# A change to a kernel

A Trainium2 kernel in raw Bass. Each change is traced through the code before it is run; then its result is given, and at the end why.

## The inputs

From the reference program:

~~~python
kernel_name = 'mk_adaln_d1_jaxref_r8_98c7db'
~~~

The reference program's inputs, by name, type and shape:

~~~text
L0_attn_x: float32 [4, 512, 128]
L0_attn_w_q: float32 [128, 128]
L0_attn_w_k: float32 [128, 128]
L0_attn_w_v: float32 [128, 128]
L0_attn_g_q: float32 [8]
L0_attn_g_k: float32 [8]
L0_attn_w_o: float32 [128, 128]
L0_attn_b_o: float32 [128]
L0_attn_gamma: float32 [128]
L0_attn_beta: float32 [128]
L0_ffn_Ws: float32 [128, 8]
L0_ffn_bs: float32 [8]
L0_ffn_Wg: float32 [8, 128, 344]
L0_ffn_Wu: float32 [8, 128, 344]
L0_ffn_Wd: float32 [8, 344, 128]
L0_c: float32 [4, 128]
L0_wmod: float32 [128, 768]
~~~

## The kernel

This version passes the check below. Parts that the changes do not touch are left out, as marked.

~~~python
from contextlib import ExitStack
import concourse.bass as bass
from concourse import mybir
ALU = mybir.AluOpType
ACT = mybir.ActivationFunctionType
AX_X = mybir.AxisListType.X
F32 = mybir.dt.float32
F32R = mybir.dt.float32r
I32 = mybir.dt.int32
U32 = mybir.dt.uint32
P = 128
HEADS = 16
QUADS = 4
LANES = 4
THRESHOLD = 0.27
SHARPNESS = 15.0
LN_EPS = 1e-5
NORM_EPS = 1e-12
RSQRT_MAGIC = 0x5F3759DF
def adaln_block(nc, x, w_q, w_k, w_v, g_q, g_k, w_o, b_o, gamma, beta, Ws, bs, Wg, Wu, Wd, c, wmod, out):
    B, T, D = x.shape
    HD = D // HEADS
    TT = T // P
    E, _, F = Wg.shape
    FC = -(-F // P)
    FLAST = F - (FC - 1) * P
    NT = B * TT
    STEPS = QUADS * TT
    assert D == P and HD == 8 and T == TT * P and LANES * QUADS == HEADS and TT == 4
    ctx = ExitStack()
    with ctx:
        def sb(name, shape, dt=F32):
            return ctx.enter_context(nc.sbuf_tensor(name, shape, dt))
        def sem(name):
            return ctx.enter_context(nc.semaphore(name))
# ... lines 36 to 38 left out
        sg = tanh[:, 2, :, 0:F]
        hid = tanh[:, 3, :, 0:FC * P]
        ident = sb("ident", [P, P])
# ... lines 42 to 56 left out
        mod = sb("mod", [P, B, 6, D])
        mtmp = sb("mtmp", [P, 2, D])
        gab = sb("gab", [P, B, D])
        wgh = sb("wgh", [P, E, F], F32R)
        wgl = sb("wgl", [P, E, F], F32R)
        wuh = sb("wuh", [P, E, F], F32R)
        wul = sb("wul", [P, E, F], F32R)
        wdh = sb("wdh", [P, E, FC, D], F32R)
        wdl = sb("wdl", [P, E, FC, D], F32R)
        wraw = sb("wraw", [P, 2, FC * D])
        iota8 = sb("iota8", [P, E])
        xin = sb("xin", [P, B, TT, D])
        x1 = xin
        h2T = sb("h2T", [P, TT, D])
        h2h = sb("h2h", [P, NT, P], F32R)
        h2l = sb("h2l", [P, NT, P], F32R)
        lg = sb("lg", [P, NT, E])
        st = sb("st", [P, TT, 6])
        mv = sb("mv", [P, TT, 2])
        ve = sb("ve", [P, TT])
        rstd = sb("rstd", [P, TT])
# ... lines 78 to 82 left out
        sq = sb("sq", [P, 2, TT, D])
# ... lines 84 to 87 left out
        ex = sb("ex", [P, 2, TT, HEADS, 2, 2, HD])
# ... lines 89 to 93 left out
        gvz = sb("gvz", [P, TT, QUADS, LANES, 32])
        QA = sb("QA", [P, QUADS, TT * P], F32R)
        KA = sb("KA", [P, QUADS, TT * P], F32R)
        GQT = sb("GQT", [P, TT * P])
# ... lines 98 to 102 left out
        ve2 = sb("ve2", [P, TT])
        rstd2 = sb("rstd2", [P, TT])
        h2 = sb("h2", [P, TT, D])
        topi = sb("topi", [P, NT, 8], U32)
        free = sq[:].rearrange("p a t d -> p (a t d)")
        top = free[:, 0:NT * 8].rearrange("p (t k) -> p t k", k=8)
        topf = free[:, NT * 8:NT * 16].rearrange("p (t k) -> p t k", k=8)
        wts = free[:, NT * 16:NT * 24].rearrange("p (t k) -> p t k", k=8)
        oh = free[:, NT * 24:NT * 40].rearrange("p (a t k) -> p a t k", a=2, k=8)
        w12 = free[:, NT * 40:NT * 42].rearrange("p (a t) -> p a t", a=2)
        dl = free[:, NT * 42:NT * 43]
        th = free[:, NT * 43:NT * 44]
        ytmp = sb("ytmp", [P, D])
        hTh = QA[:, 0:2, 0:FC * P].rearrange("p a (k q) -> p a k q", k=FC)
        hTl = KA[:, 0:2, 0:FC * P].rearrange("p a (k q) -> p a k q", k=FC)
        S = ctx.enter_context(nc.psum_tensor("S", [P, 2, 2, 512], F32))
        AV = ctx.enter_context(nc.psum_tensor("AV", [P, 512], F32))
        R = ctx.enter_context(nc.psum_tensor("R", [P, 3, 512], F32))
        s_c, s_wm, s_wqkv, s_small, s_bo = sem("s_c"), sem("s_wm"), sem("s_wqkv"), sem("s_small"), sem("s_bo")
# ... lines 122 to 124 left out
        out_stored = sem("out_stored")
# ... lines 126 to 152 left out
        ring_full = sem("ring_full")
        ring_free = sem("ring_free")
        operand_ready = sem("operand_ready")
        scores_ready = sem("scores_ready")
        tanh_ready = sem("tanh_ready")
# ... lines 158 to 161 left out
        rstd2_ready = sem("rstd2_ready")
        xh2_ready = sem("xh2_ready")
        h2_ready = sem("h2_ready")
        h2l_ready = sem("h2l_ready")
        split_ready = sem("split_ready")
        wsplit = sem("wsplit")
        wlo = sem("wlo")
        dl_ready = sem("dl_ready")
        th_ready = sem("th_ready")
        gu_ready = sem("gu_ready")
        silu_ready = sem("silu_ready")
        hid_ready = sem("hid_ready")
        hidT_ps = sem("hidT_ps")
        hTh_ready = sem("hTh_ready")
        hTl_ready = sem("hTl_ready")
        down_done = sem("down_done")
        y_ready = sem("y_ready")
        yo_ready = sem("yo_ready")
        xs = x.rearrange("b (p t) d -> p b t d", t=TT)
        outs = out.rearrange("b (p t) d -> p b t d", t=TT)
        NW = 2 * E
        def copies(a, u):
# ... lines 184 to 186 left out
        USE = {}
        order = []
        def use(*key):
            USE[key] = len(order)
            order.append(key)
# ... lines 192 to 226 left out
        def _(sp):
            sp.dma_start(wm[:], wmod).then_inc(s_wm, 16)
            sp.dma_start(xin[:, 0], xs[:, 0]).then_inc(s_x[0], 16)
            sp.dma_start(wqk[:, 0], w_q).then_inc(s_wqkv, 16)
            sp.dma_start(wqk[:, 1], w_k).then_inc(s_wqkv, 16)
            sp.dma_start(wv[:], w_v).then_inc(s_wqkv, 16)
            for lane in range(LANES):
                src = w_o.rearrange("(i j d) n -> j i d n", i=QUADS, j=LANES)[lane]
                for i in range(QUADS):
                    r0 = 32 * lane + HD * i
                    sp.dma_start(wo[r0:r0 + HD, :], src[i]).then_inc(s_wo, 16)
            for b in range(1, B):
                sp.dma_start(xin[:, b], xs[:, b]).then_inc(s_x[b], 16)
            sp.dma_start(bo[:], b_o.partition_broadcast(P)).then_inc(s_bo, 16)
            sp.wait_ge(consts_ready, 1)
            for n in range(3 * E):
                if n >= 2:
                    sp.wait_ge(wlo, n - 1)
                if n < NW:
                    W = Wg if n < E else Wu
                    sp.dma_start(wraw[:, n % 2, 0:F], W[n % E]).then_inc(s_raw[n % 2], 16)
                else:
                    e = n - NW
                    sp.dma_start(wraw[:, n % 2, 0:(FC - 1) * D],
                                 Wd[e, 0:(FC - 1) * P].rearrange("(k p) d -> p k d", p=P)).then_inc(s_raw[n % 2], 16)
                    sp.dma_start(wraw[0:FLAST, n % 2, (FC - 1) * D:FC * D],
                                 Wd[e, (FC - 1) * P:F]).then_inc(s_raw[n % 2], 16)
            for t in range(NT):
                sp.wait_ge(yo_ready, t + 1)
                sp.dma_start(outs[:, t // TT, t % TT], x1[:, t // TT, t % TT]).then_inc(out_stored, 16)
            sp.wait_ge(out_stored, 16 * NT)
        @block.gpsimd
        def _(pool):
            g = nc.gpsimd
            chain = [0]
            def link(ins):
                chain[0] += 1
                ins.then_inc(pool_chain, 1)
                pool.wait_ge(pool_chain, chain[0])
            link(g.memset(ident[:], 0.0))
            g.affine_select(out=ident[:], in_=ident[:], compare_op=ALU.not_equal, fill=1.0, base=0,
                            pattern=[[-1, P]], channel_multiplier=1).then_inc(ident_ready, 1)
            g.memset(mhalf[:], -0.5)
            g.memset(gvz[:], 0.0)
            g.memset(wraw[:], 0.0)
            g.memset(tanh_bias[:], -THRESHOLD * SHARPNESS)
            g.memset(ones[:], 1.0)
            g.iota(iota8[:], [[1, E]], base=0, channel_multiplier=0,
                   allow_small_or_imprecise_dtypes=True).then_inc(consts_ready, 1)
            pool.wait_ge(s_wqkv, 48)
            g.tensor_copy(wvp[:].rearrange("p (j i d) -> p i j d", j=LANES, i=QUADS),
                          wv[:].rearrange("p (i j d) -> p i j d", i=QUADS, j=LANES)).then_inc(wvp_ready, 1)
            def power(dst, src, ready, n):
                pool.wait_ge(ready, n)
                return g.tensor_tensor(dst, src, mhalf[:], ALU.pow)
            def weights(n):
                pool.wait_ge(wsplit, n + 1)
                if n < NW:
                    hi, lo = ((wgh, wgl), (wuh, wul))[n // E]
                    e = n % E
                    g.tensor_tensor(lo[:, e], wraw[:, n % 2, 0:F], hi[:, e].bitcast(F32),
                                    ALU.subtract).then_inc(wlo, 1)
                else:
                    e = n - NW
                    g.tensor_tensor(wdl[:, e].rearrange("p k d -> p (k d)"), wraw[:, n % 2],
                                    wdh[:, e].rearrange("p k d -> p (k d)").bitcast(F32),
                                    ALU.subtract).then_inc(wlo, 1)
# ... lines 294 to 343 left out
            def residual(b):
                if b >= 1:
                    pool.wait_ge(var2_ready, b)
                g.tensor_tensor(xb[:], xin[:, b], gab[:, b].unsqueeze(1).to_broadcast([P, TT, D]),
                                ALU.add).then_inc(xb_ready, 1)
            def modulate(b):
                pool.wait_ge(xh2_ready, b + 1)
                link(g.tensor_tensor(h2[:], h2[:], mod[:, b, 4].unsqueeze(1).to_broadcast([P, TT, D]), ALU.mult))
                g.tensor_tensor(h2[:], h2[:], mod[:, b, 3].unsqueeze(1).to_broadcast([P, TT, D]),
                                ALU.add).then_inc(h2_ready, 1)
            def h2_lo(b):
                pool.wait_ge(split_ready, b + 1)
                g.tensor_tensor(h2l[:, TT * b:TT * (b + 1)], h2T[:],
                                h2h[:, TT * b:TT * (b + 1)].bitcast(F32), ALU.subtract).then_inc(h2l_ready, 1)
            def norm2(b):
                power(rstd2[:], ve2[:], var2_ready, b + 1).then_inc(rstd2_ready, 1)
            pool.wait_ge(mod_ready, 1)
            pool.wait_ge(s_bo, 16)
            for b in range(B):
                g.tensor_tensor(gab[:, b], mod[:, b, 2], bo[:], ALU.mult).then_inc(gab_ready, 1)
            pool.wait_ge(s_small, 16 * 6)
            pool.wait_ge(gab_ready, B)
            norms(0)
            squares(0)
# ... lines 368 to 374 left out
            for b in range(B):
# ... lines 376 to 388 left out
                for _ in range(3 * E // B):
                    weights(n)
                    n += 1
                if b >= 1:
                    h2_lo(b - 1)
                if more:
                    gated(b + 1)
                    for i in range(QUADS - 1):
# ... lines 397 to 401 left out
            residual(B - 1)
            norm2(B - 1)
            modulate(B - 1)
            h2_lo(B - 1)
        @block.scalar
        def _(act):
            a = nc.scalar
            with nc.allow_non_contiguous_dma(reason="small transposed and column loads"):
                act.dma_start(cT[:], c.rearrange("b d -> d b")).then_inc(s_c, 16)
                act.dma_start(gam[:], gamma.rearrange("(d a) -> d a", a=1)).then_inc(s_small, 16)
                act.dma_start(bet[:], beta.rearrange("(d a) -> d a", a=1)).then_inc(s_small, 16)
            act.dma_start(gqk[:, 0], g_q.partition_broadcast(P)).then_inc(s_small, 16)
            act.dma_start(gqk[:, 1], g_k.partition_broadcast(P)).then_inc(s_small, 16)
            act.dma_start(ws[:], Ws).then_inc(s_small, 16)
            act.dma_start(bsb[:], bs.partition_broadcast(P)).then_inc(s_small, 16)
            act.wait_ge(s_c, 16)
            a.activation(siluc[:], cT[:], ACT.Silu).then_inc(silu_c_ready, 1)
            def gates(b):
                act.wait_ge(dots_ready, b + 1)
                if b >= 1:
                    act.wait_ge(gate_ready, b)
                a.activation(gt[:], dots[:], ACT.Tanh, scale=0.5).then_inc(gt_ready, 1)
            gates(0)
            act.wait_ge(consts_ready, 1)
            for b in range(B):
                for s in range(STEPS):
                    for pr in range(2):
                        n = 2 * (STEPS * b + s) + pr
                        act.wait_ge(scores_ready, n + 1)
                        if n >= 4:
                            act.wait_ge(av_done, (n - 4) // 2 + 1)
                        a.activation(tanh[:, n % 4], S[:, pr], ACT.Tanh, bias=tanh_bias[:, 0:1],
                                     scale=SHARPNESS).then_inc(tanh_ready, 1)
                    if s == 11 and b + 1 < B:
                        gates(b + 1)
            act.wait_ge(dl_ready, 1)
            a.activation(th, dl, ACT.Tanh, scale=0.5).then_inc(th_ready, 1)
            for n in range(NT * E):
                act.wait_ge(gu_ready, n + 1)
                if n >= 2:
                    act.wait_ge(hid_ready, n - 1)
                a.activation(sg[:, n % 2], S[:, n % 2, 0, 0:F], ACT.Silu).then_inc(silu_ready, 1)
        @block.vector
        def _(dve):
            v = nc.vector
            chain = [0]
            def link(ins):
                chain[0] += 1
                ins.then_inc(dve_chain, 1)
                dve.wait_ge(dve_chain, chain[0])
            def full(*key):
                dve.wait_ge(ring_full, USE[key] + 1)
                return R[:, USE[key] % 3]
            dve.wait_ge(silu_c_ready, 1)
# ... lines 456 to 482 left out
            def normalize(dst, src, mv, rstd, ready, n):
                dve.wait_ge(ready, n)
                for tt in range(TT):
                    last = v.tensor_scalar(dst[:, tt], src[:, tt], mv[:, tt, 0:1], rstd[:, tt:tt + 1],
                                           ALU.subtract, ALU.mult)
                return last
# ... lines 489 to 563 left out
            def fuse(b):
# ... lines 565 to 567 left out
                dve.wait_ge(ring_free, USE[("csum", b)] + 1)
                v.scalar_tensor_tensor(fT[:], AV[:], Cs[:, 0:1], GQT[:], ALU.add, ALU.mult).then_inc(fused_ready, 1)
            def post_x1(b):
                r = full("wo", b)
                dve.wait_ge(xb_ready, b + 1)
                v.tensor_tensor(x1[:, b], r[:].rearrange("p (t d) -> p t d", t=TT),
                                mod[:, b, 2].unsqueeze(1).to_broadcast([P, TT, D]), ALU.mult).then_inc(ring_free, 1)
                dve.wait_ge(ring_free, USE[("wo", b)] + 1)
                link(v.tensor_tensor(x1[:, b], x1[:, b], xb[:], ALU.add))
                stats(x1[:, b], st2, mv2, ve2, var2_ready)
            def post_norm(b):
                if b >= 1:
                    dve.wait_ge(ring_full, USE[("h2T", b - 1)] + 1)
                normalize(h2, x1[:, b], mv2, rstd2, rstd2_ready, b + 1).then_inc(xh2_ready, 1)
            def post_h2(b):
                r = full("h2T", b)
                if b >= 1:
                    dve.wait_ge(h2l_ready, b)
                v.tensor_copy(h2T[:].rearrange("p t d -> p (t d)"), r[:]).then_inc(ring_free, 1)
                dve.wait_ge(ring_free, USE[("h2T", b)] + 1)
                v.tensor_copy(h2h[:, TT * b:TT * (b + 1)], h2T[:]).then_inc(split_ready, 1)
                r = full("logit", b)
                v.tensor_tensor(lg[:, TT * b:TT * (b + 1)], r[:, 0:TT * E].rearrange("p (t e) -> p t e", e=E),
                                bsb[:].unsqueeze(1).to_broadcast([P, TT, E]), ALU.add).then_inc(ring_free, 1)
            def weights(n):
                dve.wait_ge(s_raw[n % 2], raw_count(n))
                if n < NW:
                    hi = (wgh, wuh)[n // E]
                    v.tensor_copy(hi[:, n % E], wraw[:, n % 2, 0:F]).then_inc(wsplit, 1)
                else:
                    v.tensor_copy(wdh[:, n - NW].rearrange("p k d -> p (k d)"), wraw[:, n % 2]).then_inc(wsplit, 1)
            def raw_count(n):
                return 16 * sum(1 if m < NW else 2 for m in range(n % 2, n + 1, 2))
# ... lines 601 to 643 left out
            post_norm(B - 1)
            post_h2(B - 1)
            dve.wait_ge(ring_free, len(order))
            for t in range(NT):
                last = v.max(top[:, t], lg[:, t])
            link(last)
            for t in range(NT):
                last = v.max_index(topi[:, t], top[:, t], lg[:, t])
            link(last)
            v.tensor_tensor(dl, top[:, :, 0], top[:, :, 1], ALU.subtract).then_inc(dl_ready, 1)
            link(v.tensor_copy(topf, topi[:]))
            dve.wait_ge(th_ready, 1)
            v.tensor_scalar(w12[:, 0], th, 0.5, 0.5, ALU.mult, ALU.add)
            link(v.tensor_scalar(w12[:, 1], th, -0.5, 0.5, ALU.mult, ALU.add))
            for k in range(2):
                link(v.tensor_tensor(oh[:, k], iota8[:].unsqueeze(1).to_broadcast([P, NT, E]),
                                     topf[:, :, k:k + 1].to_broadcast([P, NT, E]), ALU.is_equal))
                link(v.tensor_tensor(oh[:, k], oh[:, k], w12[:, k].unsqueeze(2).to_broadcast([P, NT, E]), ALU.mult))
            link(v.tensor_tensor(wts, oh[:, 0], oh[:, 1], ALU.add))
            def finish(t):
                dve.wait_ge(down_done, E * (t + 1))
                y = R[:, t % 2, 0:D]
                x1t = x1[:, t // TT, t % TT]
                link(v.tensor_tensor(ytmp[:], y, mod[:, t // TT, 5], ALU.mult))
                v.tensor_tensor(x1t, ytmp[:], x1t, ALU.add).then_inc(yo_ready, 1)
            link(v.memset(hid[:, :, F:FC * P], 0.0))
            N = NT * E
            for n in range(N + 1):
                if n < N:
                    t, e = n // E, n % E
                    dve.wait_ge(silu_ready, n + 1)
                    if n >= 2:
                        dve.wait_ge(hidT_ps, n - 1)
                    v.scalar_tensor_tensor(hid[:, n % 2, 0:F], sg[:, n % 2], wts[:, t, e:e + 1], S[:, n % 2, 1, 0:F],
                                           ALU.mult, ALU.mult).then_inc(hid_ready, 1)
                if n >= 1:
                    m = n - 1
                    dve.wait_ge(hidT_ps, m + 1)
                    if m >= 2:
                        dve.wait_ge(down_done, m - 1)
                    ps = (AV, R[:, 2])[m % 2]
                    v.tensor_copy(hTh[:, m % 2].rearrange("p k d -> p (k d)"), ps[:, 0:FC * P]).then_inc(hTh_ready, 1)
                    dve.wait_ge(hTh_ready, m + 1)
                    v.tensor_tensor(hTl[:, m % 2].rearrange("p k d -> p (k d)"), ps[:, 0:FC * P],
                                    hTh[:, m % 2].rearrange("p k d -> p (k d)").bitcast(F32),
                                    ALU.subtract).then_inc(hTl_ready, 1)
                    if m % E == 2 and m >= E:
                        finish(m // E - 1)
            finish(NT - 1)
        @block.tensor
        def _(pe):
            mm = nc.tensor.matmul
            def claim(*key):
                n = USE[key]
                if n >= 3:
                    pe.wait_ge(ring_free, n - 2)
                return R[:, n % 3]
            pe.wait_ge(silu_b_ready, 1)
            pe.wait_ge(s_wm, 16)
            for b in range(B):
                for half in range(2):
# ... lines 705 to 746 left out
            def values(b, s):
                i, kt = s // TT, s % TT
                if s == 0 and b >= 1:
                    pe.wait_ge(fused_ready, b)
                if kt == 0:
                    pe.wait_ge(gvz_ready, QUADS * b + i + 1)
                for lane in range(LANES):
                    n = 2 * (STEPS * b + s) + lane // 2
                    pe.wait_ge(tanh_ready, n + 1)
                    last = mm(AV[32 * lane:32 * lane + 32, :], gvz[:, kt, i, lane], tanh[:, n % 4, lane % 2],
                              start=s == 0, stop=s == STEPS - 1)
                last.then_inc(av_done, 1)
            def post(b, part):
                if part == 0:
                    pe.wait_ge(fused_ready, b + 1)
                    r = claim("wo", b)
                    for tt in range(TT):
                        last = mm(r[:, tt * P:(tt + 1) * P], fT[:, tt * P:(tt + 1) * P], wo[:], start=True, stop=True)
                    last.then_inc(ring_full, 1)
                elif part == 1:
                    pe.wait_ge(h2_ready, b + 1)
                    transposes(("h2T", b), lambda tt: h2[:, tt])
                else:
                    r = claim("logit", b)
                    pe.wait_ge(ring_free, USE[("h2T", b)] + 1)
                    for tt in range(TT):
                        last = mm(r[:, tt * E:(tt + 1) * E], h2T[:, tt], ws[:], start=True, stop=True)
                    last.then_inc(ring_full, 1)
# ... lines 775 to 782 left out
            for b in range(B):
                more = b + 1 < B
                for s in range(STEPS):
# ... lines 786 to 797 left out
                    if b >= 1 and s in (5, 8, 9):
                        pe.wait_ge(s_wo, 16 * HEADS)
                        post(b - 1, (5, 8, 9).index(s))
                    if more and s in (12, 13, 14):
# ... lines 802 to 804 left out
            values(B - 1, STEPS - 1)
            for part in range(3):
                post(B - 1, part)
            pe.wait_ge(h2l_ready, B)
            pe.wait_ge(tanh_ready, 2 * B * STEPS)
            pe.wait_ge(ring_free, len(order))
            pe.wait_ge(wlo, 3 * E)
            def up(n):
                t, e = n // E, n % E
                if n >= 2:
                    pe.wait_ge(hid_ready, n - 1)
                G, U = S[:, n % 2, 0, 0:F], S[:, n % 2, 1, 0:F]
                mm(G, h2h[:, t], wgh[:, e], start=True, stop=False)
                mm(G, h2h[:, t], wgl[:, e], start=False, stop=False)
                mm(U, h2h[:, t], wuh[:, e], start=True, stop=False)
                mm(U, h2h[:, t], wul[:, e], start=False, stop=False)
                mm(G, h2l[:, t], wgh[:, e], start=False, stop=True)
                mm(U, h2l[:, t], wuh[:, e], start=False, stop=True).then_inc(gu_ready, 1)
            def turn(n):
                pe.wait_ge(hid_ready, n + 1)
                if n >= 2:
                    pe.wait_ge(hTl_ready, n - 1)
                ps = (AV, R[:, 2])[n % 2]
                for k in range(FC):
                    last = nc.tensor.transpose(ps[:, k * P:(k + 1) * P], hid[:, n % 2, k * P:(k + 1) * P], ident[:])
                last.then_inc(hidT_ps, 1)
            def down(n):
                t, e = n // E, n % E
                pe.wait_ge(hTl_ready, n + 1)
                if e == 0 and t >= 2:
                    pe.wait_ge(yo_ready, t - 1)
                y = R[:, t % 2, 0:D]
                for k in range(FC):
                    rows = P if k < FC - 1 else FLAST
                    hi, lo = hTh[0:rows, n % 2, k], hTl[0:rows, n % 2, k]
                    mm(y, hi, wdh[0:rows, e, k], start=e == 0 and k == 0, stop=False)
                    mm(y, hi, wdl[0:rows, e, k], start=False, stop=False)
                    last = mm(y, lo, wdh[0:rows, e, k], start=False, stop=e == E - 1 and k == FC - 1)
                last.then_inc(down_done, 1)
            N = NT * E
            for n in range(N + 2):
                if n < N:
                    up(n)
                if 1 <= n <= N:
                    turn(n - 1)
                if n >= 2:
                    down(n - 2)
_INS = ["x", "w_q", "w_k", "w_v", "g_q", "g_k", "w_o", "b_o", "gamma", "beta"]
_FFN = ["Ws", "bs", "Wg", "Wu", "Wd"]
def kernel(**inputs):
    import numpy as np
    import concourse.bacc as bacc
    from concourse.bass_utils import run_bass_kernel_spmd
    nc = bacc.Bacc("TRN2", target_bir_lowering=False, num_devices=1)
    names = ["L0_attn_" + n for n in _INS] + ["L0_ffn_" + n for n in _FFN] + ["L0_c", "L0_wmod"]
    arrays, args = {}, []
    for name in names:
        a = np.ascontiguousarray(inputs[name])
        arrays[f"in_{name}"] = a
        args.append(nc.dram_tensor(f"in_{name}", a.shape, mybir.dt.from_np(a.dtype), kind="ExternalInput").ap())
    out = nc.dram_tensor("out_x", arrays["in_L0_attn_x"].shape, F32, kind="ExternalOutput").ap()
    adaln_block(nc, *args, out)
    r = run_bass_kernel_spmd(nc, [arrays], core_ids=[0])
    return r.results[0]["out_x"]
~~~

## The check

Each version is built for the chip and then run in the instruction-level simulator with its race detector on. The run must end, and the outputs must be finite and agree with the reference within bounds. A version can fail by a data race, a semaphore race, a deadlock, NaN or inf, wrong values, a read of memory that it has not written, or a refusal by the build. The simulator fills memory that was never written with NaN and refuses most reads of bytes that still belong to an earlier tile.

## Change 1, to the kernel above

~~~diff
--- before.py
+++ after.py
@@ -8,6 +8,7 @@
 F32R = mybir.dt.float32r
 I32 = mybir.dt.int32
 U32 = mybir.dt.uint32
+BF16 = mybir.dt.bfloat16
 P = 128
 HEADS = 16
 QUADS = 4
@@ -25,6 +26,10 @@
     FC = -(-F // P)
     FLAST = F - (FC - 1) * P
     NT = B * TT
+    TOP = 2
+    NK = TOP * NT
+    SLOTS = NK + E - 1
+    GRING = 4
     STEPS = QUADS * TT
     assert D == P and HD == 8 and T == TT * P and LANES * QUADS == HEADS and TT == 4
     ctx = ExitStack()
@@ -68,9 +73,9 @@
         xin = sb("xin", [P, B, TT, D])
         x1 = xin
         h2T = sb("h2T", [P, TT, D])
-        h2h = sb("h2h", [P, NT, P], F32R)
-        h2l = sb("h2l", [P, NT, P], F32R)
         lg = sb("lg", [P, NT, E])
+        h2rows = nc.dram_tensor("h2rows", (NT * P, D), F32, kind="Internal").ap()
+        yrows = nc.dram_tensor("yrows", (NK * P + P, D), F32, kind="Internal").ap()
         st = sb("st", [P, TT, 6])
         mv = sb("mv", [P, TT, 2])
         ve = sb("ve", [P, TT])
@@ -103,18 +108,47 @@
         ve2 = sb("ve2", [P, TT])
         rstd2 = sb("rstd2", [P, TT])
         h2 = sb("h2", [P, TT, D])
+        tri = sb("tri", [P, P], BF16)
+        onesq = sb("onesq", [P, P], BF16)
+        iotap = sb("iotap", [P, P], BF16)
+        iotas = sb("iotas", [P, SLOTS])
+        part1 = sb("part1", [P, 1])
+        knum = sb("knum", [P, 2, NK])
+        top = sb("top", [P, NT, 8])
         topi = sb("topi", [P, NT, 8], U32)
-        free = sq[:].rearrange("p a t d -> p (a t d)")
-        top = free[:, 0:NT * 8].rearrange("p (t k) -> p t k", k=8)
-        topf = free[:, NT * 8:NT * 16].rearrange("p (t k) -> p t k", k=8)
-        wts = free[:, NT * 16:NT * 24].rearrange("p (t k) -> p t k", k=8)
-        oh = free[:, NT * 24:NT * 40].rearrange("p (a t k) -> p a t k", a=2, k=8)
-        w12 = free[:, NT * 40:NT * 42].rearrange("p (a t) -> p a t", a=2)
-        dl = free[:, NT * 42:NT * 43]
-        th = free[:, NT * 43:NT * 44]
-        ytmp = sb("ytmp", [P, D])
+        topf = sb("topf", [P, NT, 8])
+        dl = sb("dl", [P, NT])
+        th = sb("th", [P, NT])
+        w12 = sb("w12", [P, TOP, NT])
+        oh = sb("oh", [P, TOP, NT, E])
+        pick = sb("pick", [P, NT, E], BF16)
+        before = sb("before", [P, NT + 1, E], BF16)
+        tot = sb("tot", [P, 4, E])
+        toti = sb("toti", [P, E], I32)
+        tend = sb("tend", [P, E])
+        tbase = sb("tbase", [P, E])
+        slot3 = sb("slot3", [P, NT, E])
+        slotm = sb("slotm", [P, TOP, NT, E])
+        slot = sb("slot", [P, NK])
+        sloti = sb("sloti", [P, 3, NK], I32)
+        slotf = sb("slotf", [P, 2, NK])
+        lo1h = gvz[:].rearrange("p t i j e -> p (t i j e)").bitcast(BF16)[:, 0:NK * P].rearrange(
+            "p (n q) -> p n q", q=P)
+        hi1h = ex[:].rearrange("p a t h u v d -> p (a t h u v d)").bitcast(BF16)[:, 0:NK * 3 * SLOTS].rearrange(
+            "p (n a j) -> p n a j", n=NK, a=3)
+        eotc = sb("eotc", [P, SLOTS, E])
+        eotf = sb("eotf", [P, SLOTS])
+        eot = sb("eot", [P, SLOTS], I32)
+        inv = sb("inv", [P, 4, SLOTS])
+        gidx = sb("gidx", [P, SLOTS], I32)
+        sidx = sb("sidx", [P, SLOTS], I32)
+        xg = sb("xg", [P, GRING, D])
+        xTh = sb("xTh", [P, 2, P], F32R)
+        xTl = sb("xTl", [P, 2, P], F32R)
+        yv = sb("yv", [P, GRING, D])
         hTh = QA[:, 0:2, 0:FC * P].rearrange("p a (k q) -> p a k q", k=FC)
         hTl = KA[:, 0:2, 0:FC * P].rearrange("p a (k q) -> p a k q", k=FC)
+        y12 = ex[:].rearrange("p a t h u v d -> p a (t h u v d)").rearrange("p a (n d) -> p a n d", d=D)
         S = ctx.enter_context(nc.psum_tensor("S", [P, 2, 2, 512], F32))
         AV = ctx.enter_context(nc.psum_tensor("AV", [P, 512], F32))
         R = ctx.enter_context(nc.psum_tensor("R", [P, 3, 512], F32))
@@ -162,7 +196,20 @@
         rstd2_ready = sem("rstd2_ready")
         xh2_ready = sem("xh2_ready")
         h2_ready = sem("h2_ready")
-        h2l_ready = sem("h2l_ready")
+        h2_stored = sem("h2_stored")
+        route_in = sem("route_in")
+        rank_ready = sem("rank_ready")
+        onehot_ready = sem("onehot_ready")
+        inv_ready = sem("inv_ready")
+        idx_ready = sem("idx_ready")
+        gathered = [sem(f"gathered{i}") for i in range(GRING)]
+        scattered = [sem(f"scattered{i}") for i in range(GRING)]
+        xT_ps = sem("xT_ps")
+        xTh_ready = sem("xTh_ready")
+        xTl_ready = sem("xTl_ready")
+        y_loaded = [sem(f"y_loaded{b}") for b in range(B)]
+        y1_ready = sem("y1_ready")
+        mix_ready = sem("mix_ready")
         split_ready = sem("split_ready")
         wsplit = sem("wsplit")
         wlo = sem("wlo")
@@ -177,6 +224,9 @@
         down_done = sem("down_done")
         y_ready = sem("y_ready")
         yo_ready = sem("yo_ready")
+        XT0 = 512 - P
+        HP = (AV, R[:, 2])
+        assert F <= XT0
         xs = x.rearrange("b (p t) d -> p b t d", t=TT)
         outs = out.rearrange("b (p t) d -> p b t d", t=TT)
         NW = 2 * E
@@ -251,10 +301,16 @@
                                  Wd[e, 0:(FC - 1) * P].rearrange("(k p) d -> p k d", p=P)).then_inc(s_raw[n % 2], 16)
                     sp.dma_start(wraw[0:FLAST, n % 2, (FC - 1) * D:FC * D],
                                  Wd[e, (FC - 1) * P:F]).then_inc(s_raw[n % 2], 16)
-            for t in range(NT):
-                sp.wait_ge(yo_ready, t + 1)
-                sp.dma_start(outs[:, t // TT, t % TT], x1[:, t // TT, t % TT]).then_inc(out_stored, 16)
-            sp.wait_ge(out_stored, 16 * NT)
+            yr_v = yrows[0:NK * P].rearrange("(k b t p) d -> b k p t d", k=TOP, b=B, t=TT)
+            for i in range(GRING):
+                sp.wait_ge(scattered[i], 16 * len(range(i, SLOTS, GRING)))
+            for b in range(B):
+                for k in range(TOP):
+                    sp.dma_start(y12[:, k, TT * b:TT * (b + 1)], yr_v[b, k]).then_inc(y_loaded[b], 16)
+            for b in range(B):
+                sp.wait_ge(yo_ready, b + 1)
+                sp.dma_start(outs[:, b], x1[:, b]).then_inc(out_stored, 16)
+            sp.wait_ge(out_stored, 16 * B)
         @block.gpsimd
         def _(pool):
             g = nc.gpsimd
@@ -271,6 +327,18 @@
             g.memset(wraw[:], 0.0)
             g.memset(tanh_bias[:], -THRESHOLD * SHARPNESS)
             g.memset(ones[:], 1.0)
+            g.memset(onesq[:], 1.0)
+            g.memset(before[:, 0], 0.0)
+            link(g.memset(tri[:], 1.0))
+            g.affine_select(out=tri[:], in_=tri[:], compare_op=ALU.is_gt, fill=0.0, base=0,
+                            pattern=[[1, P]], channel_multiplier=-1)
+            g.iota(iotap[:], [[1, P]], base=0, channel_multiplier=0, allow_small_or_imprecise_dtypes=True)
+            g.iota(iotas[:], [[1, SLOTS]], base=0, channel_multiplier=0, allow_small_or_imprecise_dtypes=True)
+            g.iota(part1[:], [[0, 1]], base=1, channel_multiplier=1, allow_small_or_imprecise_dtypes=True)
+            g.iota(knum[:, 0], [[0, TOP], [1, NT]], base=0, channel_multiplier=0,
+                   allow_small_or_imprecise_dtypes=True)
+            g.iota(knum[:, 1], [[NT, TOP], [0, NT]], base=0, channel_multiplier=0,
+                   allow_small_or_imprecise_dtypes=True)
             g.iota(iota8[:], [[1, E]], base=0, channel_multiplier=0,
                    allow_small_or_imprecise_dtypes=True).then_inc(consts_ready, 1)
             pool.wait_ge(s_wqkv, 48)
@@ -351,10 +419,9 @@
                 link(g.tensor_tensor(h2[:], h2[:], mod[:, b, 4].unsqueeze(1).to_broadcast([P, TT, D]), ALU.mult))
                 g.tensor_tensor(h2[:], h2[:], mod[:, b, 3].unsqueeze(1).to_broadcast([P, TT, D]),
                                 ALU.add).then_inc(h2_ready, 1)
-            def h2_lo(b):
-                pool.wait_ge(split_ready, b + 1)
-                g.tensor_tensor(h2l[:, TT * b:TT * (b + 1)], h2T[:],
-                                h2h[:, TT * b:TT * (b + 1)].bitcast(F32), ALU.subtract).then_inc(h2l_ready, 1)
+                pool.wait_ge(h2_ready, b + 1)
+                pool.dma_start(h2rows[TT * P * b:TT * P * (b + 1)].rearrange("(t p) d -> p t d", p=P),
+                               h2[:]).then_inc(h2_stored, 16)
             def norm2(b):
                 power(rstd2[:], ve2[:], var2_ready, b + 1).then_inc(rstd2_ready, 1)
             pool.wait_ge(mod_ready, 1)
@@ -389,8 +456,6 @@
                 for _ in range(3 * E // B):
                     weights(n)
                     n += 1
-                if b >= 1:
-                    h2_lo(b - 1)
                 if more:
                     gated(b + 1)
                     for i in range(QUADS - 1):
@@ -402,7 +467,22 @@
             residual(B - 1)
             norm2(B - 1)
             modulate(B - 1)
-            h2_lo(B - 1)
+            pool.wait_ge(h2_stored, 16 * B)
+            pool.wait_ge(idx_ready, 2)
+            def gather(j):
+                if j >= GRING:
+                    pool.wait_ge(xT_ps, j - GRING + 1)
+                pool.indirect_dma_start(xg[:, j % GRING], None, h2rows,
+                                        bass.IndirectOffsetOnAxis(ap=gidx[:, j:j + 1], axis=0)
+                                        ).then_inc(gathered[j % GRING], 16)
+            for j in range(GRING - 1):
+                gather(j)
+            for j in range(SLOTS):
+                if j + GRING - 1 < SLOTS:
+                    gather(j + GRING - 1)
+                pool.wait_ge(y_ready, j + 1)
+                pool.indirect_dma_start(yrows, bass.IndirectOffsetOnAxis(ap=sidx[:, j:j + 1], axis=0),
+                                        yv[:, j % GRING], None).then_inc(scattered[j % GRING], 16)
         @block.scalar
         def _(act):
             a = nc.scalar
@@ -435,12 +515,26 @@
                     if s == 11 and b + 1 < B:
                         gates(b + 1)
             act.wait_ge(dl_ready, 1)
-            a.activation(th, dl, ACT.Tanh, scale=0.5).then_inc(th_ready, 1)
-            for n in range(NT * E):
-                act.wait_ge(gu_ready, n + 1)
-                if n >= 2:
-                    act.wait_ge(hid_ready, n - 1)
-                a.activation(sg[:, n % 2], S[:, n % 2, 0, 0:F], ACT.Silu).then_inc(silu_ready, 1)
+            a.activation(th[:], dl[:], ACT.Tanh, scale=0.5).then_inc(th_ready, 1)
+            for j in range(SLOTS + 1):
+                if j < SLOTS:
+                    act.wait_ge(xT_ps, j + 1)
+                    a.activation(xTh[:, j % 2], S[:, j % 2, 0, XT0:XT0 + P], ACT.Copy).then_inc(xTh_ready, 1)
+                    act.wait_ge(gu_ready, j + 1)
+                    a.activation(sg[:, j % 2], S[:, j % 2, 0, 0:F], ACT.Silu).then_inc(silu_ready, 1)
+                if j >= 1:
+                    m = j - 1
+                    act.wait_ge(hidT_ps, m + 1)
+                    if m >= 2:
+                        act.wait_ge(down_done, m - 1)
+                    a.activation(hTh[:, m % 2].rearrange("p k d -> p (k d)"), HP[m % 2][:, 0:FC * P],
+                                 ACT.Copy).then_inc(hTh_ready, 1)
+            for b in range(B):
+                act.wait_ge(y_loaded[b], 16 * TOP)
+                for tt in range(TT):
+                    n = TT * b + tt
+                    last = a.activation(y12[:, 0, n], y12[:, 0, n], ACT.Copy, scale=w12[:, 0, n:n + 1])
+                last.then_inc(y1_ready, 1)
         @block.vector
         def _(dve):
             v = nc.vector
@@ -578,17 +672,35 @@
             def post_norm(b):
                 if b >= 1:
                     dve.wait_ge(ring_full, USE[("h2T", b - 1)] + 1)
+                if b >= 1:
+                    dve.wait_ge(h2_stored, 16 * b)
                 normalize(h2, x1[:, b], mv2, rstd2, rstd2_ready, b + 1).then_inc(xh2_ready, 1)
             def post_h2(b):
                 r = full("h2T", b)
                 if b >= 1:
-                    dve.wait_ge(h2l_ready, b)
+                    dve.wait_ge(ring_full, USE[("logit", b - 1)] + 1)
                 v.tensor_copy(h2T[:].rearrange("p t d -> p (t d)"), r[:]).then_inc(ring_free, 1)
-                dve.wait_ge(ring_free, USE[("h2T", b)] + 1)
-                v.tensor_copy(h2h[:, TT * b:TT * (b + 1)], h2T[:]).then_inc(split_ready, 1)
                 r = full("logit", b)
                 v.tensor_tensor(lg[:, TT * b:TT * (b + 1)], r[:, 0:TT * E].rearrange("p (t e) -> p t e", e=E),
                                 bsb[:].unsqueeze(1).to_broadcast([P, TT, E]), ALU.add).then_inc(ring_free, 1)
+                dve.wait_ge(ring_free, USE[("logit", b)] + 1)
+                choose(b)
+            def choose(b):
+                n0, n1 = TT * b, TT * (b + 1)
+                for n in range(n0, n1):
+                    last = v.max(top[:, n], lg[:, n])
+                link(last)
+                for n in range(n0, n1):
+                    last = v.max_index(topi[:, n], top[:, n], lg[:, n])
+                link(last)
+                link(v.tensor_copy(topf[:, n0:n1], topi[:, n0:n1]))
+                for k in range(TOP):
+                    last = v.tensor_tensor(oh[:, k, n0:n1], iota8[:].unsqueeze(1).to_broadcast([P, TT, E]),
+                                           topf[:, n0:n1, k:k + 1].to_broadcast([P, TT, E]), ALU.is_equal)
+                link(last)
+                link(v.tensor_tensor(pick[:, n0:n1], oh[:, 0, n0:n1], oh[:, 1, n0:n1], ALU.add))
+                for n in range(n0, n1):
+                    link(v.tensor_tensor(before[:, n + 1], before[:, n], pick[:, n], ALU.add))
             def weights(n):
                 dve.wait_ge(s_raw[n % 2], raw_count(n))
                 if n < NW:
@@ -644,52 +756,90 @@
             post_norm(B - 1)
             post_h2(B - 1)
             dve.wait_ge(ring_free, len(order))
-            for t in range(NT):
-                last = v.max(top[:, t], lg[:, t])
+            link(v.memset(hid[:, :, F:FC * P], 0.0))
+            v.tensor_tensor(dl[:], top[:, :, 0], top[:, :, 1], ALU.subtract).then_inc(dl_ready, 1)
+            dve.wait_ge(rank_ready, 1)
+            rank, total = R[:, 0, 0:NT * E], R[:, 0, NT * E:NT * E + E]
+            link(v.tensor_scalar(toti[:], total, float(P - 1), None, ALU.add))
+            link(v.tensor_scalar(toti[:], toti[:], 7, None, ALU.arith_shift_right))
+            link(v.tensor_copy(tot[:, 0], toti[:]))
+            cur = 0
+            for step in (1, 2, 4):
+                v.tensor_copy(tot[:, cur + 1, 0:step], tot[:, cur, 0:step])
+                link(v.tensor_tensor(tot[:, cur + 1, step:E], tot[:, cur, step:E], tot[:, cur, 0:E - step], ALU.add))
+                cur += 1
+            link(v.tensor_tensor(tbase[:], tot[:, 3], tot[:, 0], ALU.subtract))
+            link(v.tensor_scalar(tbase[:], tbase[:], float(P), None, ALU.mult))
+            link(v.tensor_tensor(slot3[:], rank.rearrange("p (n e) -> p n e", e=E),
+                                 tbase[:].unsqueeze(1).to_broadcast([P, NT, E]), ALU.add))
+            for k in range(TOP):
+                last = v.tensor_tensor(slotm[:, k], oh[:, k], slot3[:], ALU.mult)
             link(last)
-            for t in range(NT):
-                last = v.max_index(topi[:, t], top[:, t], lg[:, t])
-            link(last)
-            v.tensor_tensor(dl, top[:, :, 0], top[:, :, 1], ALU.subtract).then_inc(dl_ready, 1)
-            link(v.tensor_copy(topf, topi[:]))
+            link(v.tensor_reduce(slot[:], slotm[:].rearrange("p k n e -> p (k n) e"), AX_X, ALU.add))
+            link(v.tensor_copy(sloti[:, 0], slot[:]))
+            v.tensor_scalar(sloti[:, 1], sloti[:, 0], P - 1, None, ALU.bitwise_and)
+            link(v.tensor_scalar(sloti[:, 2], sloti[:, 0], 7, None, ALU.arith_shift_right))
+            link(v.tensor_copy(slotf[:], sloti[:, 1:3]))
+            link(v.tensor_tensor(hi1h[:, :, 2], iotas[:].unsqueeze(1).to_broadcast([P, NK, SLOTS]),
+                                 slotf[:, 1].unsqueeze(2).to_broadcast([P, NK, SLOTS]), ALU.is_equal))
+            v.tensor_scalar(hi1h[:, :, 0], hi1h[:, :, 2], part1[:, 0:1], None, ALU.mult)
+            v.tensor_tensor(hi1h[:, :, 1], hi1h[:, :, 2], knum[:, 0].unsqueeze(2).to_broadcast([P, NK, SLOTS]),
+                            ALU.mult)
+            v.tensor_tensor(hi1h[:, :, 2], hi1h[:, :, 2], knum[:, 1].unsqueeze(2).to_broadcast([P, NK, SLOTS]),
+                            ALU.mult)
+            for n in range(NK):
+                v.tensor_scalar(lo1h[:, n], iotap[:], slotf[:, 0, n:n + 1], None,
+                                ALU.is_equal).then_inc(onehot_ready, 1)
+            link(v.tensor_tensor(eotc[:], iotas[:].unsqueeze(2).to_broadcast([P, SLOTS, E]),
+                                 tot[:, 3].unsqueeze(1).to_broadcast([P, SLOTS, E]), ALU.is_ge))
+            link(v.tensor_reduce(eotf[:], eotc[:], AX_X, ALU.add))
+            v.tensor_scalar(eot[:], eotf[:], float(E - 1), None, ALU.min).then_inc(idx_ready, 1)
+            dve.wait_ge(inv_ready, 1)
+            got = R[:, 1, 0:3 * SLOTS].rearrange("p (a j) -> p a j", a=3)
+            link(v.tensor_copy(inv[:, 0:3], got))
+            link(v.tensor_scalar(inv[:, 3], inv[:, 1], float(P), -1.0, ALU.mult, ALU.add))
+            link(v.tensor_tensor(inv[:, 1], inv[:, 3], inv[:, 0], ALU.add))
+            v.tensor_scalar(gidx[:], inv[:, 1], 0.0, None, ALU.max)
+            link(v.scalar_tensor_tensor(inv[:, 2], inv[:, 2], float(P), inv[:, 1], ALU.mult, ALU.add))
+            link(v.tensor_scalar(inv[:, 0], inv[:, 0], 0.0, part1[:, 0:1], ALU.is_equal, ALU.mult))
+            link(v.tensor_scalar(inv[:, 3], inv[:, 0], 0.0, float(NK * P), ALU.is_gt, ALU.mult))
+            link(v.tensor_tensor(inv[:, 0], inv[:, 0], inv[:, 3], ALU.add))
+            v.tensor_tensor(sidx[:], inv[:, 0], inv[:, 2], ALU.add).then_inc(idx_ready, 1)
             dve.wait_ge(th_ready, 1)
-            v.tensor_scalar(w12[:, 0], th, 0.5, 0.5, ALU.mult, ALU.add)
-            link(v.tensor_scalar(w12[:, 1], th, -0.5, 0.5, ALU.mult, ALU.add))
-            for k in range(2):
-                link(v.tensor_tensor(oh[:, k], iota8[:].unsqueeze(1).to_broadcast([P, NT, E]),
-                                     topf[:, :, k:k + 1].to_broadcast([P, NT, E]), ALU.is_equal))
-                link(v.tensor_tensor(oh[:, k], oh[:, k], w12[:, k].unsqueeze(2).to_broadcast([P, NT, E]), ALU.mult))
-            link(v.tensor_tensor(wts, oh[:, 0], oh[:, 1], ALU.add))
-            def finish(t):
-                dve.wait_ge(down_done, E * (t + 1))
-                y = R[:, t % 2, 0:D]
-                x1t = x1[:, t // TT, t % TT]
-                link(v.tensor_tensor(ytmp[:], y, mod[:, t // TT, 5], ALU.mult))
-                v.tensor_tensor(x1t, ytmp[:], x1t, ALU.add).then_inc(yo_ready, 1)
-            link(v.memset(hid[:, :, F:FC * P], 0.0))
-            N = NT * E
-            for n in range(N + 1):
-                if n < N:
-                    t, e = n // E, n % E
-                    dve.wait_ge(silu_ready, n + 1)
-                    if n >= 2:
-                        dve.wait_ge(hidT_ps, n - 1)
-                    v.scalar_tensor_tensor(hid[:, n % 2, 0:F], sg[:, n % 2], wts[:, t, e:e + 1], S[:, n % 2, 1, 0:F],
-                                           ALU.mult, ALU.mult).then_inc(hid_ready, 1)
-                if n >= 1:
-                    m = n - 1
-                    dve.wait_ge(hidT_ps, m + 1)
-                    if m >= 2:
-                        dve.wait_ge(down_done, m - 1)
-                    ps = (AV, R[:, 2])[m % 2]
-                    v.tensor_copy(hTh[:, m % 2].rearrange("p k d -> p (k d)"), ps[:, 0:FC * P]).then_inc(hTh_ready, 1)
+            v.tensor_scalar(w12[:, 0], th[:], 0.5, 0.5, ALU.mult, ALU.add)
+            link(v.tensor_scalar(w12[:, 1], th[:], -0.5, 0.5, ALU.mult, ALU.add))
+            for j in range(SLOTS + 2):
+                if j < SLOTS:
+                    dve.wait_ge(xTh_ready, j + 1)
+                    v.tensor_tensor(xTl[:, j % 2], S[:, j % 2, 0, XT0:XT0 + P], xTh[:, j % 2].bitcast(F32),
+                                    ALU.subtract).then_inc(xTl_ready, 1)
+                    dve.wait_ge(silu_ready, j + 1)
+                    if j >= 2:
+                        dve.wait_ge(hidT_ps, j - 1)
+                    v.tensor_tensor(hid[:, j % 2, 0:F], sg[:, j % 2], S[:, j % 2, 1, 0:F],
+                                    ALU.mult).then_inc(hid_ready, 1)
+                if 1 <= j <= SLOTS:
+                    m = j - 1
                     dve.wait_ge(hTh_ready, m + 1)
-                    v.tensor_tensor(hTl[:, m % 2].rearrange("p k d -> p (k d)"), ps[:, 0:FC * P],
+                    v.tensor_tensor(hTl[:, m % 2].rearrange("p k d -> p (k d)"), HP[m % 2][:, 0:FC * P],
                                     hTh[:, m % 2].rearrange("p k d -> p (k d)").bitcast(F32),
                                     ALU.subtract).then_inc(hTl_ready, 1)
-                    if m % E == 2 and m >= E:
-                        finish(m // E - 1)
-            finish(NT - 1)
+                if j >= 2:
+                    m = j - 2
+                    dve.wait_ge(down_done, m + 1)
+                    if m >= GRING:
+                        dve.wait_ge(scattered[m % GRING], 16 * (m // GRING))
+                    v.tensor_copy(yv[:, m % GRING], R[:, m % 2, 0:D]).then_inc(y_ready, 1)
+            for b in range(B):
+                dve.wait_ge(y1_ready, b + 1)
+                for tt in range(TT):
+                    n = TT * b + tt
+                    last = v.scalar_tensor_tensor(y12[:, 0, n], y12[:, 1, n], w12[:, 1, n:n + 1], y12[:, 0, n],
+                                                  ALU.mult, ALU.add)
+                link(last)
+                y = y12[:, 0, TT * b:TT * (b + 1)]
+                link(v.tensor_tensor(y, y, mod[:, b, 5].unsqueeze(1).to_broadcast([P, TT, D]), ALU.mult))
+                v.tensor_tensor(x1[:, b], y, x1[:, b], ALU.add).then_inc(yo_ready, 1)
         @block.tensor
         def _(pe):
             mm = nc.tensor.matmul
@@ -805,50 +955,71 @@
             values(B - 1, STEPS - 1)
             for part in range(3):
                 post(B - 1, part)
-            pe.wait_ge(h2l_ready, B)
-            pe.wait_ge(tanh_ready, 2 * B * STEPS)
-            pe.wait_ge(ring_free, len(order))
+            pe.wait_ge(dl_ready, 1)
+            rank = R[:, 0, 0:NT * E]
+            mm(rank, onesq[:], before[:, 0:NT].rearrange("p n e -> p (n e)"), start=True, stop=False)
+            mm(rank, tri[:], pick[:].rearrange("p n e -> p (n e)"), start=False, stop=True)
+            mm(R[:, 0, NT * E:NT * E + E], onesq[:], before[:, NT], start=True, stop=True).then_inc(rank_ready, 1)
+            for n in range(NK):
+                pe.wait_ge(onehot_ready, n + 1)
+                last = mm(R[:, 1, 0:3 * SLOTS], lo1h[:, n], hi1h[:, n].rearrange("p a j -> p (a j)"),
+                          start=n == 0, stop=n == NK - 1)
+            last.then_inc(inv_ready, 1)
             pe.wait_ge(wlo, 3 * E)
-            def up(n):
-                t, e = n // E, n % E
-                if n >= 2:
-                    pe.wait_ge(hid_ready, n - 1)
-                G, U = S[:, n % 2, 0, 0:F], S[:, n % 2, 1, 0:F]
-                mm(G, h2h[:, t], wgh[:, e], start=True, stop=False)
-                mm(G, h2h[:, t], wgl[:, e], start=False, stop=False)
-                mm(U, h2h[:, t], wuh[:, e], start=True, stop=False)
-                mm(U, h2h[:, t], wul[:, e], start=False, stop=False)
-                mm(G, h2l[:, t], wgh[:, e], start=False, stop=True)
-                mm(U, h2l[:, t], wuh[:, e], start=False, stop=True).then_inc(gu_ready, 1)
-            def turn(n):
-                pe.wait_ge(hid_ready, n + 1)
-                if n >= 2:
-                    pe.wait_ge(hTl_ready, n - 1)
-                ps = (AV, R[:, 2])[n % 2]
+            pe.wait_ge(idx_ready, 2)
+            def expert(j):
+                return nc.tensor.value_load(eot[0:1, j:j + 1], min_val=0, max_val=E - 1)
+            def turn_x(j):
+                pe.wait_ge(gathered[j % GRING], 16 * (j // GRING + 1))
+                if j >= 2:
+                    pe.wait_ge(hid_ready, j - 1)
+                nc.tensor.transpose(S[:, j % 2, 0, XT0:XT0 + P], xg[:, j % GRING], ident[:]).then_inc(xT_ps, 1)
+            def up(j, e):
+                pe.wait_ge(xTl_ready, j + 1)
+                G, U = S[:, j % 2, 0, 0:F], S[:, j % 2, 1, 0:F]
+                hi, lo = xTh[:, j % 2], xTl[:, j % 2]
+                def w(t):
+                    return t[:, bass.ds(e, 1)].rearrange("p a f -> p (a f)")
+                mm(G, hi, w(wgh), start=True, stop=False)
+                mm(G, hi, w(wgl), start=False, stop=False)
+                mm(U, hi, w(wuh), start=True, stop=False)
+                mm(U, hi, w(wul), start=False, stop=False)
+                mm(G, lo, w(wgh), start=False, stop=True)
+                mm(U, lo, w(wuh), start=False, stop=True).then_inc(gu_ready, 1)
+            def turn(j):
+                pe.wait_ge(hid_ready, j + 1)
+                if j >= 2:
+                    pe.wait_ge(hTl_ready, j - 1)
                 for k in range(FC):
-                    last = nc.tensor.transpose(ps[:, k * P:(k + 1) * P], hid[:, n % 2, k * P:(k + 1) * P], ident[:])
+                    last = nc.tensor.transpose(HP[j % 2][:, k * P:(k + 1) * P], hid[:, j % 2, k * P:(k + 1) * P],
+                                               ident[:])
                 last.then_inc(hidT_ps, 1)
-            def down(n):
-                t, e = n // E, n % E
-                pe.wait_ge(hTl_ready, n + 1)
-                if e == 0 and t >= 2:
-                    pe.wait_ge(yo_ready, t - 1)
-                y = R[:, t % 2, 0:D]
+            def down(j, e):
+                pe.wait_ge(hTl_ready, j + 1)
+                if j >= 2:
+                    pe.wait_ge(y_ready, j - 1)
+                y = R[:, j % 2, 0:D]
+                def w(t, k, rows):
+                    return t[0:rows, bass.ds(e, 1), k].rearrange("p a d -> p (a d)")
                 for k in range(FC):
                     rows = P if k < FC - 1 else FLAST
-                    hi, lo = hTh[0:rows, n % 2, k], hTl[0:rows, n % 2, k]
-                    mm(y, hi, wdh[0:rows, e, k], start=e == 0 and k == 0, stop=False)
-                    mm(y, hi, wdl[0:rows, e, k], start=False, stop=False)
-                    last = mm(y, lo, wdh[0:rows, e, k], start=False, stop=e == E - 1 and k == FC - 1)
+                    hi, lo = hTh[0:rows, j % 2, k], hTl[0:rows, j % 2, k]
+                    mm(y, hi, w(wdh, k, rows), start=k == 0, stop=False)
+                    mm(y, hi, w(wdl, k, rows), start=False, stop=False)
+                    last = mm(y, lo, w(wdh, k, rows), start=False, stop=k == FC - 1)
                 last.then_inc(down_done, 1)
-            N = NT * E
-            for n in range(N + 2):
-                if n < N:
-                    up(n)
-                if 1 <= n <= N:
-                    turn(n - 1)
-                if n >= 2:
-                    down(n - 2)
+            es = {}
+            turn_x(0)
+            for j in range(SLOTS + 2):
+                if j < SLOTS:
+                    es[j] = expert(j)
+                    up(j, es[j])
+                if 1 <= j <= SLOTS:
+                    turn(j - 1)
+                if j + 1 < SLOTS:
+                    turn_x(j + 1)
+                if j >= 2:
+                    down(j - 2, es[j - 2])
 _INS = ["x", "w_q", "w_k", "w_v", "g_q", "g_k", "w_o", "b_o", "gamma", "beta"]
 _FFN = ["Ws", "bs", "Wg", "Wu", "Wd"]
 def kernel(**inputs):
~~~

### Trace

1. The hunks in order.
 - Constants: BF16, TOP=2, NK, SLOTS=NK+E-1, GRING=4.
 - Buffers: h2h and h2l go. DRAM h2rows and yrows arrive, yrows with NK*P+P rows. The `sq` aliases other than `wts` become own tensors, routing tables are added, lo1h aliases gvz, and hi1h and y12 alias ex.
 - Semaphores: h2l_ready goes; per-slot `gathered`/`scattered` arrays, idx_ready, y_loaded and others arrive. `F <= XT0` is asserted.
 - SP: loads yrows into y12 and stores per b.
 - Pool: more constants, h2 stored to DRAM, gathers and scatters.
 - ACT: xTh, Silu, hTh, scaling of y12.
 - DVE: choose(b), slot arithmetic, a new expert loop, the mix.
 - PE: rank and inverse matmuls, a slot loop with register-selected weights.

2. Constants on Pool. `link(g.memset(tri[:], 1.0))` precedes the affine_select, which keeps 1 where i-p>0, so tri.T @ pick counts earlier partitions. Values up to 128 are exact in bf16. `before[:, 0]` is set before `consts_ready`; DVE's `xb_ready` wait comes from later Pool work, so choose(0) sees it.

3. h2 and h2T. Does post_norm(b) overwrite h2 while the store reads it? It waits `h2_stored, 16 * b`, and only b stores are issued by then, since store b follows xh2_ready b+1. The transposes are covered by ring_full of h2T b-1. h2T's old guard was h2l_ready; the new one is `ring_full, USE[("logit", b - 1)] + 1`, the matmuls that read it. Both hold.

4. Aliases. SLOTS is 23 if E=8 and B=2. gvz holds 2048 fp32, 4096 bf16, against NK*P=2048. ex holds 4096 fp32, 8192 bf16, against 16*3*23=1104. y12 has 16 row tiles per half against NT=8. PE's gvz reads precede the final ring_free wait on DVE. y12 loads follow every scatter, long after the hi1h matmuls. Earlier readers of ex lie in left-out functions.

5. Routing arithmetic. tot runs 0→1→2→3 with steps 1, 2, 4, an inclusive prefix over eight experts. tbase=(tot3-tot0)*128. Sum of ceil(count/128) is at most NK+7=SLOTS, so all entries fit. For a real entry inv gives p+1, n, k*NT: gidx=128n+p and sidx=128(k*NT+n)+p. For a padding entry all three are 0: inv1=-1, gidx=0, inv0=p+1+128*NK, and sidx=128*NK+p. The last legal row is NK*P+P-1, so the bounds hold and rows 0 to NK*P-1 are all written.

6. Unlinked DVE neighbours. hi1h[:, :, 2] is read by two ops, then overwritten in place by a third without `link`. That is write after read, with no reader of a fresh write; the first write was linked. The Trainium skill measures stale reads after writes on this engine and says a next op that is not held can start early, but names no failure of this shape. Residual doubt is small. For gidx, sidx's increment comes later in the same strict queue.

7. PSUM. rank and total share R[:, 0]; the second start=True clears bits and not data, after rank has accumulated. inv uses R[:, 1], 69 columns. down(0) and down(1) reuse these banks after `idx_ready, 2`, hence after the DVE reads. In the loop xT (columns 384 to 511) and G share a bank: up(j) waits xTl_ready j+1, which follows ACT's xTh read, so no reader is on the bank. turn_x(j) waits hid_ready j-1, which covers the Silu, xTl and U reads of j-2.

8. Loop trips. j=0: gather 0, turn_x(0), xTh, xTl, up(0), Silu, hid(0). turn_x(6) needs gather 6, issued at Pool trip 3 before its y_ready 4 wait, once trip 2's y_ready 3 and xT_ps 3 are met. ACT's hTh(4) needs down_done 3, issued at J=4. DVE's yv(3) needs down(3), which needs y_ready 2. Trips 23 and 24 drain turn(22), down(21), down(22). No cycle appears.

9. Dropped waits. ACT's `hid_ready` wait before sg[j%2] is gone. gu_ready j+1 needs xTl(j), queued on DVE after hid(j-2); turn_x(j) also waits hid_ready j-1. Covered. xTh[j%2] is rewritten after gu_ready j-1, so up(j-2) has read it.

10. Ring semaphores. gather j+4 waits xT_ps j+1, after PE saw gathered j complete. scatter j+4 needs yv(j+4), where DVE waited `scattered[m % GRING], 16 * (m // GRING)`. One DMA is in flight per semaphore, which suits the Trainium skill's rule of one semaphore per in-flight slot (DMA page).

11. Can two scatters touch the same DRAM bytes? Scatter j and scatter j+1 use different semaphores. Between them Pool waits `y_ready, j + 2` and, where gather j+4 is issued, xT_ps j+1; yv(j+1) waits for the scatter of j-3, not j. So up to four scatters are outstanding in the last slots, where no gather is issued between them. Real rows are disjoint across slots. Padding rows are not: step 5 gives row NK*P+p for partition p in every slot. A partly filled expert tail has partition 127 as padding, and each unused trailing slot pads all 128 partitions.

12. With B=2 and E=8, 16 full tiles of entries are spread over 23 slots. If the experts need 20 tiles, slots 20, 21 and 22 are all padding and scatter to rows NK*P to NK*P+127. Scatter 21 issues after y_ready 22, which never mentions scatter 20's completion. Could the common Pool queue order them? The Trainium skill's DMA page says DMAs through the same engine and queue are not ordered and that the completion semaphore is the ordering available. So these are unordered writes to the same DRAM rows. No output reads them, so values are unharmed, but the accesses overlap. How exactly the detector resolves DRAM rows indexed by `sidx` is not printed.

13. Mix. y_loaded[b] receives two loads, waited at 32. ACT scales half 0, DVE waits y1_ready, adds half 1 and links before the mod multiply. w12 is linked before the loop. SP's loads wait all scattered totals, so yrows reads are ordered.

14. Space and operands. h2h and h2l free about 8 KiB for NT=8; the additions come to about 9 to 10 KiB, small growth. GpSimd ops stay off PSUM, PE outputs go to PSUM, bf16 matmul pairs match, and F32R pairs match. F is 344 by the printed shape of `L0_ffn_Wg`, and XT0 is 384, so the assertion holds.

15. Weighing. Compute rings, banks and index arithmetic close. What remains is the padding rows of yrows, written by consecutive scatters with no completion wait between them. The hi1h write after read is the lesser doubt. The forecast is a data race in DRAM, with a pass possible if the detector treats one queue's scatters as ordered.

Verdict before the run: it fails with a data race (chance of passing: 45 in 100).

### Result

The version failed with a data race.

~~~text
RaceCondition: Single-core race (core 0)
WRITE(yrows) without proper synchronization with prior op WRITE(yrows) that updates scattered3 to 144, but this WRITE only waited on scattered3 >= 128. Both are SDMA packets (numbered per (queue, engine) ring, over the whole run, in the order their producers registered them): prior is packet #78 on SWDGE queue 0 (qPoolDynamic) engine 7; current is packet #79 on SWDGE queue 0 (qPoolDynamic) engine 7: same ring (engine 7), but no packet from #78 up to (not including) #79 carries DMB or WB, and a bit on the later packet itself orders nothing before it. Remedy: DMB or WB on the earlier packet (or  [cut]
Prior Instruction I-720 :  PL DMACopy out=[dt.float32@yrows_set:[[128, 4224], [1, 128]]] in=[dt.float32@yv_set+384:[[512, 128], [1, 128]], dt.int32@sidx_set+35:[[39, 128], [1, 1]], R[Pool_last_index_718]] queue=qPoolDynamic mode=Copy oob_is_err=True cce_op=AluOpType.bypass single_packet=False ant_dge_precooked=False  update:S[scattered3]+=16
Current Instruction I-724 :  PL DMACopy out=[dt.float32@yrows_set:[[128, 4224], [1, 128]]] in=[dt.float32@yv_set:[[512, 128], [1, 128]], dt.int32@sidx_set+36:[[39, 128], [1, 1]], R[Pool_last_index_722]] queue=qPoolDynamic mode=Copy oob_is_err=True cce_op=AluOpType.bypass single_packet=False ant_dge_precooked=False  update:S[scattered0]+=16
~~~

## Trying a fix

Steps 11 and 12 found it. 144 on `scattered3` is scatter 35's full count and 128 is scatter 31's. I-720 reads `sidx` column 35, I-724 column 36, neither waiting for the other; both packets, #78 and #79, use engine 7's ring. The remedy text is cut.

~~~diff
--- before.py
+++ after.py
@@ -482,4 +482,6 @@
                     gather(j + GRING - 1)
                 pool.wait_ge(y_ready, j + 1)
+                if j >= 1:
+                    pool.wait_ge(scattered[(j - 1) % GRING], 16 * ((j - 1) // GRING + 1))
                 pool.indirect_dma_start(yrows, bass.IndirectOffsetOnAxis(ap=sidx[:, j:j + 1], axis=0),
                                         yv[:, j % GRING], None).then_inc(scattered[j % GRING], 16)
~~~

Before scatter 36, Pool now waits for `scattered3` at 144, so all earlier scatters have landed. The next increment of each waited semaphore comes from scatter j+3, issued after the wait, so none is miscounted. No cycle arises: gather j+3 is issued first, and scatter j-1 needs nothing later. No space is added. The remaining risk is a fault in the last slots or in the mix, which the stopped run may not have reached. Chance of passing: 88 in 100.

The patched version passed the check.

The run confirms that waiting for the previous scatter removes the reported race and hides no second fault in this check; the patched version was not run on a chip. The wait cures the fault. The shared padding rows in `sidx` were the other place to mend.

## Why change 1 failed

Two writes to the same rows need an order, and the Trainium skill's DMA page gives the kernel author the completion semaphore for it, not a shared queue or engine. Before the change no tile had such a shared target: SP stored each `t` to its own slice of `outs`. On a chip the padding writes would be unordered too, but `yr_v` reads only `yrows[0:NK * P]`, so by the code no output is harmed.

The trace in hindsight. The forecast was right, and steps 11 and 12 decided it. The assumed B=2 is false: from the message, 4224 = 33*128 gives NK=32, and the index step of 39 gives SLOTS=39, hence E=8, NT=16, B=4. Step 4 "against NK*P=2048" is 4096, filling `lo1h` exactly; "16*3*23=1104" is 32*3*39=3744, which still fits; "against NT=8" is 16, filling `y12` exactly. Step 7 "69 columns" is 117. Step 8 "Trips 23 and 24" are 39 and 40, and they drain turn(38), down(37) and down(38). Step 12 "16 full tiles of entries are spread over 23 slots" is 32 over 39, so its example of 20 tiles with slots 20 to 22 unused cannot occur here. Step 14 "free about 8 KiB" is 16 KiB; the declared additions sum to about 15 KiB, not "9 to 10 KiB", so with `ytmp` gone too there is a small saving and not "small growth". On step 12's doubt, the run reached scatter 36 before a report, which by itself does not show whether the checker tells the indexed rows apart. Step 6's in-place `hi1h` write passes unchanged in the patched version. What step 4 leaves open, the earlier `ex` readers, lies in left-out code.

To carry over. When padding entries of several indirect scatters may be in flight together, compute their destination rows: writes to a shared dump row are unordered unless a scatter is issued only after the completion of every earlier scatter that writes that row, even where no output reads it.
